# A change to a kernel

A Trainium2 kernel in raw Bass. Each change is traced through the code before it is run; then its result is given, and at the end why.

## The inputs

The reference program's inputs, by name, type and shape:

~~~text
L0_attn_data: float32 [4, 512, 512]
L0_attn_mask: int32 [512, 512]
L0_attn_weight: float32 [512, 512]
L0_attn_bias: float32 [512]
L0_ffn_c1_w: float32 [16, 512]
L0_ffn_c2_w: float32 [1792, 16]
L0_ffn_w1: float32 [1792, 512]
L0_ffn_w2t: float32 [1792, 512]
L1_attn_Wqkv: float32 [512, 384]
L1_attn_bqkv: float32 [384]
L1_attn_Wo: float32 [128, 512]
L1_attn_bo: float32 [512]
L1_ffn_base_w: float32 [512, 512]
L1_ffn_base_b: float32 [512]
L1_ffn_A: float32 [64, 512]
L1_ffn_B: float32 [16, 512, 64]
L1_ffn_router_w: float32 [16, 512]
~~~

## The kernel

This version passes the check below. Parts that the changes do not touch are left out, as marked.

~~~python
from contextlib import ExitStack
import concourse.bass as bass
import numpy as np
from concourse import mybir
P = 128
BANK = 512
ALU = mybir.AluOpType
ACT = mybir.ActivationFunctionType
AX = mybir.AxisListType
F32 = mybir.dt.float32
F32R = mybir.dt.float32r
BF16 = mybir.dt.bfloat16
# ... lines 13 to 32 left out
    out: bass.AP,
    experts: int,
):
# ... lines 36 to 42 stand in the diff
    SEG = 32
    KD = D // P
    TT = S // P
    CH = B
    PIECES = -(-INTER // BANK)
    PW = [min(BANK, INTER - p * BANK) for p in range(PIECES)]
    KE = E * R // P
# ... lines 50 to 55 left out
    x_rows = x_in.rearrange("b (t p) d -> b p t d", p=P)
# ... lines 57 to 64 left out
    with ctx:
        def sem(name):
            return ctx.enter_context(nc.semaphore(name))
# ... lines 68 to 70 left out
            def take(self, name, shape, dt=F32):
                t = nc.alloc_sbuf_tensor_at(name, shape, dt, offset=self.end)
                size = int(np.prod(shape[1:])) * mybir.dt.size(dt)
                self.end += -(-size // 32) * 32
                return t
        def raw_at(name, shape, offset):
            return nc.alloc_sbuf_tensor_at(name, shape, F32, offset=offset)
        def phase(at):
            return -(-at // BANK) * BANK
        few = Span(-(-nc.sbuf_base // 64) * 64)
        ident = few.take("ident", [P, P])
        ident_bf = few.take("ident_bf", [P, P], BF16)
        restart = few.take("restart", [P, BANK], BF16)
        restart_e = few.take("restart_e", [P, TT * E])
# ... lines 85 to 90 stand in the diff
        comb = few.take("comb", [P, TT, E])
        gate_p = few.take("gate_p", [P, TT, E])
        is_top = few.take("is_top", [P, TT, E])
        top_cnt = few.take("top_cnt", [P, TT, E])
        top_w = few.take("top_w", [P, 2, TT, E])
        row_a = few.take("row_a", [P, TT])
        top_p = few.take("top_p", [P, 2, TT])
        s_max = few.take("s_max", [P, TT])
        s_neg = few.take("s_neg", [P, TT])
        p_sum = few.take("p_sum", [P, TT])
        p_inv = few.take("p_inv", [P, TT])
        seg_top = few.take("seg_top", [P, BANK // SEG])
        both = Span(phase(few.end))
        x_tile = both.take("x_tile", [P, TT, D])
# ... lines 105 to 107 left out
        xT_hi = both.take("xT_hi", [P, KD, S], F32R)
        xT_lo = both.take("xT_lo", [P, KD, S], F32R)
# ... lines 110 to 112 left out
        c1_stack = span_c.take("c1_stack", [P, KD, P], F32R)
        c1_nat = span_c.take("c1_nat", [P, KD, RANK])
        span_s = Span(phase(span_c.end))
        ws_hi = span_s.take("ws_hi", [P, KD, D], F32R)
        ws_raw = raw_at("ws_raw", [P, KD, D], span_s.end)
        ws_lo = span_s.take("ws_lo", [P, KD, D], F32R)
# ... lines 119 to 126 left out
        w1_hi_t = span_1h.take("w1_hi_t", [P, IT, KD, P], F32R)
        span_1l = Span(span_1h.end)
        w1_raw = raw_at("w1_raw", [P, IT, KD, P], span_1l.end)
        w1_lo_t = span_1l.take("w1_lo_t", [P, IT, KD, P], F32R)
# ... lines 131 to 136 left out
        base_hi = next_1h.take("base_hi", [P, KD, D], F32R)
        base_raw = raw_at("base_raw", [P, KD, D], next_1l.end)
        base_lo = next_1l.take("base_lo", [P, KD, D], F32R)
# ... lines 140 to 142 left out
        prod_hi = next_1h.take("prod_hi", [P, KE, S], F32R)
        prod = raw_at("prod", [P, KE, S], next_1l.end)
        prod_lo = next_1l.take("prod_lo", [P, KE, S], F32R)
# ... lines 146 to 148 left out
        b_hi = next_2h.take("b_hi", [P, KE, D], F32R)
        b_raw = raw_at("b_raw", [P, KE, D], next_2l.end)
        b_lo = next_2l.take("b_lo", [P, KE, D], F32R)
        pT_hi = next_2h.take("pT_hi", [P, TT, S], F32R)
        pT_lo = next_2l.take("pT_lo", [P, TT, S], F32R)
# ... lines 154 to 170 left out
        probs = rest_t.take("probs", [P, TT, S])
# ... lines 172 to 175 left out
        v_lo = rest_t.take("v_lo", [P, TT, DH], F32R)
        assert max(phase(max(span_t.end, before_h.end)) + D * 4, rest_t.end) <= nc.sbuf_usable_end
        banks = [ctx.enter_context(nc.psum_tensor(f"bank{i}", [P, BANK], F32)) for i in range(8)]
# ... lines 179 to 185 stand in the diff
        ld_moments = sem("ld_moments")
        ld_res = sem("ld_res")
        st_rows = sem("st_rows")
        ld_c1 = sem("ld_c1")
# ... lines 190 to 192 left out
        ld_w1 = [sem(f"ld_w1_{i}") for i in range(IT)]
# ... lines 194 to 200 left out
        c1_zero = sem("c1_zero")
        c1_hi = sem("c1_hi")
        c1_split = sem("c1_split")
        c2_zero = sem("c2_zero")
        c2_hi = sem("c2_hi")
        c2_split = sem("c2_split")
        ws_hi_done = sem("ws_hi_done")
        ws_split = sem("ws_split")
        w1_hi = sem("w1_hi")
        w1_lo = sem("w1_lo")
        w2_hi = sem("w2_hi")
        w2_lo = sem("w2_lo")
        mask_sum = sem("mask_sum")
        mask_cnt = sem("mask_cnt")
        mask_on = sem("mask_on")
# ... lines 216 to 221 stand in the diff
        xn_ready = sem("xn_ready")
        xT_tr = sem("xT_tr")
        xT_hi_done = sem("xT_hi_done")
# ... lines 225 to 238 left out
        up_done = sem("up_done")
# ... lines 240 to 277 left out
        p_hi_done = sem("p_hi_done")
        p_split = sem("p_split")
# ... lines 280 to 286 left out
        y_read = sem("y_read")
        o_done = sem("o_done")
        o_read = sem("o_read")
        end_y_done = sem("end_y_done")
# ... lines 291 to 298 left out
        def transpose_rows(pe, g, tt):
            pe.wait_ge(xn_ready, g * TT + tt + 1)
# ... lines 301 to 304 left out
        def rows_hi(act, g, tt):
            act.wait_ge(xT_tr, (0 if opens(g) else g - CH + 1) * TT + tt + 1)
            nc.scalar.activation(xT_hi[:, :, tt * P:(tt + 1) * P],
                                 rows_bank(g, tt)[:].rearrange("p (k t) -> p k t", k=KD), ACT.Copy).then_inc(xT_hi_done, 1)
        def rows_lo(dve, g, tt):
            dve.wait_ge(xT_hi_done, g * TT + tt + 1)
            cols = slice(tt * P, (tt + 1) * P)
            nc.vector.tensor_tensor(xT_lo[:, :, cols], rows_bank(g, tt)[:].rearrange("p (k t) -> p k t", k=KD),
                                    xT_hi[:, :, cols].bitcast(F32), ALU.subtract).then_inc(xT_done, 1)
        def rows_stats(dve, g, tt):
            if tt == 0:
                dve.wait_ge(ld_x, g * 16 + 16)
            nc.vector.bn_stats(bn[:, tt, :], x_tile[:, tt, :]).then_inc(stats_in, 1)
        def rows_moments():
            for tt in range(TT):
# ... lines 320 to 341 stand in the diff
            act.wait_ge(xn_ready, g * KD + k + 1)
            nc.scalar.activation(xT_hi[:, k, :], x_tile[:, k, :], ACT.Copy).then_inc(xT_hi_done, 1)
        def turned_lo(dve, g, k):
            dve.wait_ge(xT_hi_done, g * KD + k + 1)
            nc.vector.tensor_tensor(xT_lo[:, k, :], x_tile[:, k, :], xT_hi[:, k, :].bitcast(F32), ALU.subtract).then_inc(xT_done, 1)
        def gate(gp, g, tt):
            gp.wait_ge(silu_done, g * TT + tt + 1)
            nc.gpsimd.tensor_tensor(g_tile[:, tt, :], g_tile[:, tt, :], s_tile[:, tt, :], ALU.mult).then_inc(s_free, 1)
            if tt == 0:
                gp.wait_ge(ld_res, g * 16 + 16)
            gp.wait_ge(s_free, g * TT + tt + 1 + TT)
            nc.gpsimd.tensor_tensor(g_tile[:, tt, :], g_tile[:, tt, :], x_res[:, tt, :], ALU.add).then_inc(rows_done, 1)
        def half(i):
            return slice(i * D // 2, (i + 1) * D // 2)
        def rows(tt):
            return slice(tt * P, (tt + 1) * P)
# ... lines 358 to 361 left out
        def three(dst, pairs, start=True, stop=True):
            mms = [(a, b) for ah, al, bh, bl in pairs for a, b in ((ah, bh), (ah, bl), (al, bh))]
            for n, (a, b) in enumerate(mms):
                last = nc.tensor.matmul(dst, a, b, start=(start and n == 0), stop=(stop and n == len(mms) - 1))
            return last
# ... lines 367 to 369 left out
        c2_f = first[:].bitcast(F32).rearrange("p a t n -> p (a t n)")[:, 0:INTER]
        C2_PARTS = [slice(0, BANK), slice(BANK, INTER)]
        up = [banks[0], banks[1]]
        acc = [banks[2 + tt] for tt in range(TT)]
        sel = banks[6]
        mask_bank = banks[5]
# ... lines 376 to 406 stand in the diff
                sp.dma_start(w2_raw[:, it - 2], w2[it - 2]).then_inc(ld_w2[it - 2], 16)
                if it == 4:
                    sp.dma_start(bias_a[:], b_s0.rearrange("(a n) -> a n", a=1).to_broadcast([P, D])).then_inc(ld_bias, 16)
            def turn(c, p, tt):
                sp.wait_ge(sel_count, c * NSEL + p * TT + tt + 1)
                sp.sem_inc(turns, 1)
                sp.dma_start_transpose(first[:, p % 2, 0:PW[p] // P, rows(tt)], counts[:, tt, 0:PW[p]])\
# ... lines 414 to 417 left out
            def next_b(i):
                part = slice(i * KE // 2, (i + 1) * KE // 2)
                sp.wait_ge(down_done, (CH - 1) * IT + part.stop)
                sp.dma_start(b_raw[:, part, :], lora_b[:, part, :]).then_inc(ld_b[i], 16)
            def next_rows(c, source):
                sp.wait_ge(xT_done, c * TT + TT)
                sp.dma_start(x_tile[:], source).then_inc(ld_x, 16)
                sp.dma_start(x_res[:], x_rows[c]).then_inc(ld_res, 16)
            def next_row(c, tt):
                if tt:
                    sp.wait_ge(stats_in, (c + 1) * TT + tt)
                else:
# ... lines 430 to 436 stand in the diff
            def moments_in(c):
                sp.wait_ge(st_moments, c * 32 + 32)
                sp.dma_start(bias_b[:], moments[0:1, :].to_broadcast([P, S])).then_inc(ld_moments, 16)
                sp.dma_start(row[:], moments[1:2, :].to_broadcast([P, S])).then_inc(ld_moments, 16)
            def chunk(c, source, last):
# ... lines 442 to 454 left out
                if last:
                    sp.wait_ge(s_biased, CH * TT)
                    sp.dma_start(bias_a[:], bo.rearrange("(a n) -> a n", a=1).to_broadcast([P, D])).then_inc(ld_bo, 16)
                    sp.wait_ge(xn_ready, CH * TT)
# ... lines 459 to 461 left out
                for tt in range(TT):
# ... lines 463 to 465 left out
                    if last and tt == 0:
                        sp.wait_ge(up_done, (CH - 1) * IT + KD + 1)
# ... lines 468 to 505 left out
            def rows_after(c, source):
                sp.wait_ge(xT_done, (c + CH) * TT + TT)
                sp.dma_start(x_tile[:], source).then_inc(ld_x, 16)
# ... lines 509 to 535 left out
            for i in range(2):
                sp.wait_ge(end_done, i + 1)
                sp.dma_start(out_rows[CH - 1][:, TT - 1, half(i)], g_tile[:, TT - 1, half(i)]).then_inc(st_out, 16)
            sp.wait_ge(st_out, CH * TT * 16 + 16)
        @block.gpsimd
        def _(gp):
            gp.memset(ident[:], 0.0).then_inc(consts_gp, 1)
            gp.memset(ident_bf[:], 0.0).then_inc(consts_gp, 1)
            gp.memset(neg_half[:], -0.5).then_inc(consts_gp, 1)
            gp.memset(eps[:], EPS).then_inc(consts_gp, 1)
            gp.wait_ge(consts_gp, 4)
            for m in (ident, ident_bf):
# ... lines 548 to 554 stand in the diff
            def w2_rest(it):
                gp.wait_ge(w2_hi, it + 1)
                nc.gpsimd.tensor_tensor(w2_lo_t[:, it, :], w2_raw[:, it, :], w2_hi_t[:, it, :].bitcast(F32),
                                        ALU.subtract).then_inc(w2_lo, 1)
            w1_rest(0)
            w1_rest(1)
            gp.wait_ge(c2_split, 2)
            for it in range(2, IT + 2):
                if it == 9:
                    rows_rstd(gp, 1)
# ... lines 565 to 567 left out
            gp.wait_ge(ld_bias, 16)
            nc.gpsimd.tensor_scalar(bias_a[:], bias_a[:], 0.5, 1.0, ALU.mult, ALU.mult).then_inc(half_bias, 1)
            gp.wait_ge(half_bias, 1)
            def head(c):
                for tt in range(TT):
                    gp.wait_ge(s0_read, c * TT + tt + 1)
                    nc.gpsimd.tensor_tensor(s_tile[:, tt, :], s_tile[:, tt, :], bias_a[:], ALU.add).then_inc(s_biased, 1)
            def next_layer():
                gp.wait_ge(wqkv_hi_done, 2)
                for k in range(KD):
                    nc.gpsimd.tensor_tensor(wqkv_lo[:, k, :], wqkv_raw[:, k, :], wqkv_hi[:, k, :].bitcast(F32),
                                            ALU.subtract).then_inc(wqkv_split, 1)
                nc.gpsimd.tensor_tensor(a_lo[:], a_raw[:], a_hi[:].bitcast(F32),
                                        ALU.subtract).then_inc(wqkv_split, 1)
                gp.wait_ge(ld_bo, 16)
                nc.gpsimd.tensor_scalar(bias_a[:], bias_a[:], 0.5, 1.0, ALU.mult, ALU.mult).then_inc(bo_half, 1)
                for k in range(KD):
                    gp.wait_ge(base_hi_done, k + 1)
                    nc.gpsimd.tensor_tensor(base_lo[:, k, :], base_raw[:, k, :], base_hi[:, k, :].bitcast(F32),
                                            ALU.subtract).then_inc(base_split, 1)
                gp.wait_ge(base_hi_done, KD + 1)
                nc.gpsimd.tensor_tensor(wo_lo[:], wo_raw[:], wo_hi[:].bitcast(F32),
                                        ALU.subtract).then_inc(base_split, 1)
            def next_b(ks):
                for k in ks:
                    gp.wait_ge(b_hi_done, k + 1)
# ... lines 594 to 629 left out
        def _(act):
# ... lines 631 to 662 left out
            def next_b(i):
                act.wait_ge(ld_b[i // 2], 16)
                for k in range(2 * i, 2 * i + 2):
                    nc.scalar.activation(b_hi[:, k, :], b_raw[:, k, :], ACT.Copy).then_inc(b_hi_done, 1)
            def body(c, first, last):
                for it in range(IT):
                    act.wait_ge(up_done, c * IT + it + 1)
                    if it:
                        act.wait_ge(h_split, c * IT + it)
                    nc.scalar.activation(h[:], up[it % 2][:], ACT.Relu).then_inc(relu_done, 1)
                    if first:
                        if it == 0:
                            for k in range(KD):
                                act.wait_ge(ws0_masked, k + 1)
                                nc.scalar.activation(ws_hi[:, k, :], ws_raw[:, k, :], ACT.Copy).then_inc(ws_hi_done, 1)
# ... lines 678 to 692 left out
                    nc.scalar.activation(h_hi[:, it % 2, :], h[:], ACT.Copy).then_inc(h_hi_done, 1)
                for tt in range(TT):
                    if last:
                        rows_hi(act, CH, tt)
                    else:
                        turned_hi(act, c + 1, tt)
                    if last and tt % 2:
                        next_b(2 + tt // 2)
                act.wait_ge(down_done, c * IT + IT)
# ... lines 702 to 714 stand in the diff
            t_round(0)
            w1_round(1)
            nc.scalar.activation(c2_stack[:, C2_PARTS[1]], c2_f[:, C2_PARTS[1]], ACT.Copy).then_inc(c2_hi, 1)
# ... lines 718 to 723 left out
            def probs_exp(c, tt):
                act.wait_ge(neg_max, c * TT + tt + 1)
                act.wait_ge(silu_done, (c + CH - 1) * TT + tt + 1)
                nc.scalar.activation(probs[:, tt, :], sc[tt % 2][:], ACT.Exp, bias=s_neg[:, tt:tt + 1], scale=QK_SCALE,
                                     accum_out=p_sum[:, tt:tt + 1]).then_inc(exp_done, 1)
            def prods_hi(c, kt):
                act.wait_ge(prod_done, c * KE + kt + 1)
# ... lines 731 to 737 stand in the diff
            def chunk(c, is_first, last):
                act.wait_ge(proj_done, c * 4 + 1)
                nc.scalar.activation(logits, pj[0][R:R + E, :], ACT.Copy).then_inc(logits_out, 1)
                for j in range(EPT):
                    last_read = nc.scalar.activation(res[j * R:(j + 1) * R, :], pj[0][0:R, :], ACT.Copy)
# ... lines 743 to 747 left out
                for j, src in enumerate((pj[1], sc[0], sc[1])):
                    if j == 2:
                        act.wait_ge(comb_tr, c + 1)
                        nc.scalar.activation(combT[0:E, :], tr[0][0:E, :], ACT.Copy).then_inc(comb_out, 1)
                    act.wait_ge(proj_done, c * 4 + j + 2)
                    nc.scalar.activation(qkv[:, j, :], src[:], ACT.Identity, bias=bqkv_col[:, j:j + 1]).then_inc(proj_read, 1)
                    if j < 2:
                        act.wait_ge(proj_read, c * 4 + j + 2)
                        nc.scalar.activation(qk_hi[:, j, :], qkv[:, j, :], ACT.Copy).then_inc(qk_hi_done, 1)
# ... lines 757 to 772 stand in the diff
                for tt in range(3):
                    gate_tanh(c, tt)
                if not last:
                    for tt in range(TT):
                        rows_hi(act, c + CH + 1, tt)
                    gate_tanh(c, 3)
                else:
                    for i in range(2):
                        act.wait_ge(end_g, i + 1)
                        nc.scalar.activation(probs[:, TT - 1, half(i)], g_tile[:, TT - 1, half(i)], ACT.Tanh,
                                             scale=0.5).then_inc(end_tanh, 1)
            chunk(0, True, False)
            with act.Fori(1, CH - 1) as c:
                chunk(c, False, False)
            chunk(CH - 1, False, True)
# ... lines 788 to 817 stand in the diff
            dve.wait_ge(consts_dve, 7)
            with nc.allow_low_precision(reason="counts of ones"):
                nc.vector.reduce_sum(row_cnt[:, 0:KD * MB].rearrange("p (k n) -> p k n", k=KD),
                                     mask_nat[:].rearrange("p k (n s) -> p k n s", s=SEG), AX.X).then_inc(mask_sum, 1)
            def c2_rest(i):
                dve.wait_ge(c2_hi, i + 1)
                part = c2_stack[2 * Q:3 * Q, C2_PARTS[i]]
                nc.vector.tensor_tensor(part, c2_f[2 * Q:3 * Q, C2_PARTS[i]], part.bitcast(F32),
                                        ALU.subtract).then_inc(c2_split, 1)
            def t_rest(c):
                dve.wait_ge(t_hi, c + 1)
                nc.vector.tensor_tensor(t_stack[Q:2 * Q, :], sel[Q:2 * Q, :], t_stack[Q:2 * Q, :].bitcast(F32),
                                        ALU.subtract).then_inc(t_split, 1)
# ... lines 831 to 843 left out
            def select_count(c, p, tt):
# ... lines 845 to 851 left out
                nc.vector.tensor_tensor_scan(kept[:, tt, 0:PW[p]], restart[:, 0:PW[p]], eq[:, 0:PW[p]], 0.0,
                                             ALU.mult, ALU.add).then_inc(sel_count, 1)
# ... lines 854 to 857 left out
            def body(c, last):
                for it in range(IT):
# ... lines 860 to 870 left out
                    nc.vector.scalar_tensor_tensor(h[:], which, 1.0, h[:], ALU.is_equal, ALU.mult).then_inc(h_masked, 1)
                    if last and IT - 8 <= it < IT - 4:
                        rows_stats(dve, c + 1, it - (IT - 8))
                    if last and it == IT - 4:
                        dve.wait_ge(stats_in, (c + 1) * TT + TT)
                    if not last and it in (1, 2, 3, 4):
# ... lines 877 to 882 stand in the diff
                    nc.vector.tensor_tensor(h_lo[:, it % 2, :], h[:], h_hi[:, it % 2, :].bitcast(F32),
                                            ALU.subtract).then_inc(h_split, 1)
                    if it == 0:
                        select_count(c, 1, 0)
                    if it == (IT - 4 if last else 5):
# ... lines 888 to 897 stand in the diff
                    else:
                        turned_lo(dve, c + 1, tt)
                for tt in range(TT):
                    dve.wait_ge(tanh_done, c * TT + tt + 1)
                    nc.vector.scalar_tensor_tensor(g_tile[:, tt, :], g_tile[:, tt, :], 1.0, acc[tt][:],
                                                   ALU.add, ALU.mult).then_inc(silu_done, 1)
            c2_rest(0)
            t_rest(0)
            dve.wait_ge(mask_cnt, 1)
# ... lines 907 to 920 stand in the diff
            for tt in range(1, TT):
                select(0, 0, tt)
# ... lines 923 to 931 left out
            def route(c):
# ... lines 933 to 961 left out
                step(v.tensor_tensor(top_w[:, 0], top_w[:, 0], top_w[:, 1], ALU.add))
                step(v.scalar_tensor_tensor(comb[:], top_w[:, 0], SCALING, wide(row_a), ALU.mult, ALU.mult))
                assert steps[0] == NROUTE
            def score_peak(c, tt):
# ... lines 966 to 968 left out
                nc.vector.tensor_scalar(s_neg[:, tt:tt + 1], s_max[:, tt:tt + 1], -QK_SCALE, None, ALU.mult).then_inc(neg_max, 1)
            def prods(c, kt):
                dve.wait_ge(ld_spread[kt // KG], c * EPT * 16 + EPT * 16)
# ... lines 972 to 978 stand in the diff
                if tt == 0:
                    dve.wait_ge(g_free, c + CH + 1)
                nc.vector.tensor_tensor(g_tile[:, tt, :], y[tt][:], bias_b[:], ALU.add).then_inc(y_read, 1)
            def s_out(c, tt):
# ... lines 983 to 986 left out
                nc.vector.scalar_tensor_tensor(s_tile[:, tt, :], sc[(tt + 1) % 2][:], p_inv[:, tt:tt + 1], bias_a[:],
                                               ALU.mult, ALU.add).then_inc(o_read, 1)
            def silu(c, tt):
                dve.wait_ge(tanh_done, (c + CH) * TT + tt + 1)
                nc.vector.scalar_tensor_tensor(g_tile[:, tt, :], probs[:, tt, :], 1.0, g_tile[:, tt, :],
                                               ALU.add, ALU.mult).then_inc(silu_done, 1)
            def end_tile(c):
# ... lines 994 to 997 left out
                for i in range(2):
                    g, s, t = g_tile[:, tt, half(i)], s_tile[:, tt, half(i)], probs[:, tt, half(i)]
                    dve.wait_ge(end_y_done, i + 1)
                    nc.vector.tensor_tensor(g, y_end[i][:, half(i)], bias_b[:, half(i)], ALU.add).then_inc(end_g, 1)
                    dve.wait_ge(end_g, i + 1)
                    nc.vector.tensor_tensor(s, s, g, ALU.mult).then_inc(end_gs, 1)
                    dve.wait_ge(end_gs, i + 1)
                    dve.wait_ge(end_tanh, i + 1)
                    nc.vector.scalar_tensor_tensor(g, t, 1.0, s, ALU.add, ALU.mult).then_inc(end_silu, 1)
                    dve.wait_ge(end_silu, i + 1)
                    nc.vector.tensor_tensor(g, g, x_res[:, tt, half(i)], ALU.add).then_inc(end_done, 1)
            def chunk(c, is_first, last):
# ... lines 1010 to 1012 left out
                for j in range(2):
                    dve.wait_ge(qk_hi_done, c * 2 + j + 1)
                    nc.vector.tensor_tensor(qk_lo[:, j, :], qkv[:, j, :], qk_hi[:, j, :].bitcast(F32),
                                            ALU.subtract).then_inc(qk_split, 1)
# ... lines 1017 to 1024 left out
                nc.vector.tensor_tensor(v_lo[:], tr[1][:].rearrange("p (t d) -> p t d", t=TT), v_hi[:].bitcast(F32),
                                        ALU.subtract).then_inc(v_split, 1)
                if not last:
                    dve.wait_ge(stats_in, (c + CH + 1) * TT + TT)
                score_peak(c, 1)
# ... lines 1030 to 1043 stand in the diff
                prods(c, 6)
                prods(c, 7)
                dve.wait_ge(exp_done, c * TT + TT)
                nc.vector.reciprocal(p_inv[:], p_sum[:]).then_inc(inv_step, 1)
                dve.wait_ge(inv_step, c * 2 + 1)
                nc.vector.tensor_scalar(p_inv[:], p_inv[:], 0.5, None, ALU.mult).then_inc(inv_step, 1)
                dve.wait_ge(a_hi_done, c + 1)
                nc.vector.tensor_tensor(at_lo[:], sc[0][:], at_hi[:].bitcast(F32), ALU.subtract).then_inc(a_split, 1)
# ... lines 1052 to 1070 left out
        def _(pe):
# ... lines 1072 to 1095 left out
            def up_product(c, it, early=False):
                if it >= 2:
                    pe.wait_ge(relu_done, c * IT + it - 1)
                elif not early:
                    pe.wait_ge(s0_read, c * TT + TT - 1 + it)
                pe.wait_ge(w1_lo, it + 1)
                three(up[it % 2][:], [(w1_hi_t[:, it, k, :], w1_lo_t[:, it, k, :], xT_hi[:, k, :], xT_lo[:, k, :])
                                      for k in range(KD)]).then_inc(up_done, 1)
# ... lines 1104 to 1153 left out
            def keep_going(n):
                for _ in range(n):
                    nc.tensor.matmul(banks[7][:], restart[:, 0:P], restart[:], start=True, stop=True)
            pe.wait_ge(restart_in, 2)
            keep_going(WARM[0])
            pe.wait_ge(consts_gp, 6)
            for tt in range(TT):
# ... lines 1161 to 1174 stand in the diff
            for tt in range(TT):
                s_product(0, tt, True)
                if tt < TT - 1:
# ... lines 1178 to 1190 left out
            def base(c, tt, k0=0, k1=KD):
                if k0 == 0:
                    pe.wait_ge(y_read, c * TT + tt + 1)
                    if tt < 2:
                        pe.wait_ge(proj_read, c * 4 + tt + 1)
                three(y[tt][:], [(xT_hi[:, k, rows(tt)], xT_lo[:, k, rows(tt)], base_hi[:, k, :], base_lo[:, k, :])
                                     for k in range(k0, k1)], start=(k0 == 0), stop=False)
            def lora(c, tt, k0, k1):
                for k in range(k0, k1):
                    if tt == 0:
                        pe.wait_ge(prod_split, c * KE + k + 1)
                    last = three(y[tt][:], [(prod_hi[:, k, rows(tt)], prod_lo[:, k, rows(tt)], b_hi[:, k, :], b_lo[:, k, :])],
# ... lines 1203 to 1226 stand in the diff
                    pe.wait_ge(o_read, c * TT + TT + tt - 1)
                three(sc[(tt + 1) % 2][:], [(at_hi[:, rows(tt)], at_lo[:, rows(tt)], wo_hi[:], wo_lo[:])]).then_inc(o_done, 1)
            def chunk(c, is_first, last_chunk):
# ... lines 1230 to 1233 left out
                three(pj[0][0:R + E, :], [(a_hi[:, k, :], a_lo[:, k, :], xT_hi[:, k, :], xT_lo[:, k, :])
                                          for k in range(KD)]).then_inc(proj_done, 1)
                for j, dst in enumerate((pj[1], sc[0], sc[1])):
                    if is_first and j == 1:
                        pe.wait_ge(silu_done, CH * TT)
                    if j == 1:
                        pe.wait_ge(o_read, c * TT + TT)
                    d = slice(j * DH, (j + 1) * DH)
# ... lines 1242 to 1249 stand in the diff
                        routed.then_inc(route_in, 1)
                        three(dst[:], parts[2:], start=False).then_inc(proj_done, 1)
                    elif j == 1:
                        three(dst[:], parts).then_inc(proj_done, 1)
                    else:
                        three(dst[:], parts[0:2], stop=False)
                        pe.wait_ge(route_step, c * NROUTE + NROUTE)
                        three(dst[:], parts[2:3], start=False, stop=False)
                        for tt in range(TT):
                            combined = nc.tensor.transpose(tr[0][0:E, rows(tt)], comb[:, tt, :], ident[:])
                        combined.then_inc(comb_tr, 1)
                        three(dst[:], parts[3:], start=False).then_inc(proj_done, 1)
# ... lines 1262 to 1265 left out
                base(c, 0, 0, 1)
                pe.wait_ge(proj_read, c * 4 + 4)
                for tt in range(TT):
                    last = nc.tensor.transpose(tr[1][:, rows(tt)], qkv[:, 2, rows(tt)], ident[:])
                last.then_inc(v_tr, 1)
                scores(c, 1)
                base(c, 0, 1, KD)
                scores(c, 2)
                base(c, 1, 0, 2)
# ... lines 1275 to 1294 stand in the diff
                lora(c, 1, 0, KE)
                project(c, 1)
                lora(c, 2, 0, KE)
                project(c, 2)
                if last_chunk:
# ... lines 1300 to 1302 left out
                else:
                    pe.wait_ge(y_read, c * TT + TT + 2)
# ... lines 1305 to 1316 left out
def kernel(**inputs):
    import concourse.bacc as bacc
    from concourse.bass_utils import run_bass_kernel_spmd
    x, w1, w2 = (np.asarray(inputs[n]) for n in ("L0_attn_data", "L0_ffn_w1", "L0_ffn_w2t"))
    D = x.shape[-1]
# ... lines 1322 to 1327 stand in the diff
    laid = {
        "x": x,
        "x_turned": x.transpose(0, 2, 1).reshape(x.shape[0], KD, P, -1).transpose(0, 2, 1, 3),
        "mask": by_k(np.asarray(inputs["L0_attn_mask"])),
# ... lines 1332 to 1338 stand in the diff
        "bqkv": np.asarray(inputs["L1_attn_bqkv"]),
        "wo": np.asarray(inputs["L1_attn_Wo"]),
        "bo": np.asarray(inputs["L1_attn_bo"]),
        "base_w": by_k(np.asarray(inputs["L1_ffn_base_w"])),
        "base_b": np.asarray(inputs["L1_ffn_base_b"]),
# ... lines 1344 to 1352 left out
    shape = arrays["in_x"].shape
# ... lines 1354 to 1357 left out
~~~

## The check

Each version is built for the chip and then run in the instruction-level simulator with its race detector on. The run must end, and the outputs must be finite and agree with the reference within bounds. A version can fail by a data race, a semaphore race, a deadlock, NaN or inf, wrong values, a read of memory that it has not written, or a refusal by the build. The simulator fills memory that was never written with NaN and refuses most reads of bytes that still belong to an earlier tile.

## Change 1, to the kernel above

~~~diff
--- before.py
+++ after.py
@@ -36,7 +36,7 @@
     B, S, D = x_in.shape
     IT = w1.shape[0]
     INTER = IT * P
-    RANK = c2_w.shape[0]
+    RANK = c1_w.shape[2]
     DH = wo.shape[0]
     E = experts
     R = a_w.shape[2] - E
@@ -85,6 +85,7 @@
         neg_half = few.take("neg_half", [P, TT])
         eps = few.take("eps", [P, TT])
         bn = few.take("bn", [P, TT, 6])
+        shift = few.take("shift", [P, TT])
         mean_var = few.take("mean_var", [P, TT, 2])
         rstd = few.take("rstd", [P, TT])
         bqkv_col = few.take("bqkv_col", [P, 3])
@@ -179,7 +180,7 @@
         consts_gp = sem("consts_gp")
         consts_dve = sem("consts_dve")
         restart_in = sem("restart_in")
-        ld_x_first = sem("ld_x_first")
+        ld_x_first = [sem(f"ld_x_first_{tt}") for tt in range(TT - 1)]
         ld_x = sem("ld_x")
         ld_row = sem("ld_row")
         st_moments = sem("st_moments")
@@ -216,6 +217,9 @@
         ws0_masked = sem("ws0_masked")
         half_bias = sem("half_bias")
         stats_in = sem("stats_in")
+        stats_first = sem("stats_first")
+        neg_mean = sem("neg_mean")
+        rstd_first = sem("rstd_first")
         stats = sem("stats")
         rstd_step = sem("rstd_step")
         shifted = sem("shifted")
@@ -320,22 +324,23 @@
                 last = nc.vector.bn_aggr(mean_var[:, tt, :], bn[:, tt, :])
             last.then_inc(stats, 1)
         def rows_rstd(gp, g):
-            gp.wait_ge(stats, g + 1)
+            gp.wait_ge(stats, g)
             nc.gpsimd.tensor_tensor(rstd[:], mean_var[:, :, 1], eps[:], ALU.add).then_inc(rstd_step, 1)
-            gp.wait_ge(rstd_step, g * 2 + 1)
+            gp.wait_ge(rstd_step, g * 2 - 1)
             nc.gpsimd.tensor_tensor(rstd[:], rstd[:], neg_half[:], ALU.pow).then_inc(rstd_step, 1)
         def rows_norm(dve, g, tts=range(TT)):
-            dve.wait_ge(rstd_step, g * 2 + 2)
+            dve.wait_ge(rstd_step, g * 2)
             for tt in tts:
                 nc.vector.tensor_scalar(x_tile[:, tt, :], x_tile[:, tt, :], mean_var[:, tt, 0:1],
                                         rstd[:, tt:tt + 1], ALU.subtract, ALU.mult).then_inc(xn_ready, 1)
         def turned_stats(dve, g, tt):
             dve.wait_ge(ld_row, ((g - 1) * TT + tt + 1) * 16)
             nc.vector.bn_stats(bn[:, tt, :], row[:]).then_inc(stats_in, 1)
-        def turned_norm(dve, g, k):
+        def turned_shift(dve, g, k):
             dve.wait_ge(ld_moments, g * 2 * 16)
             dve.wait_ge(ld_x, g * 16 + 16)
             nc.vector.tensor_tensor(x_tile[:, k, :], x_tile[:, k, :], bias_b[:], ALU.subtract).then_inc(shifted, 1)
+        def turned_scale(dve, g, k):
             dve.wait_ge(shifted, (g - 1) * KD + k + 1)
             nc.vector.tensor_tensor(x_tile[:, k, :], x_tile[:, k, :], row[:], ALU.mult).then_inc(xn_ready, 1)
         def turned_hi(act, g, k):
@@ -376,31 +381,29 @@
         first_bank = banks[7][:].bitcast(BF16)[:, 0:S]
         first_counts = [counts, first[:, 1]]
         NSEL = PIECES * TT
-        WARM = (28, 4)
+        WARM = (12, 2, 4)
         MB = D // SEG
         logits = qkv[R:R + E, 2, :]
         pj = [banks[0], banks[1]]
         y = [banks[tt] for tt in range(TT)]
-        y_end = [banks[3], banks[1]]
+        y_end = [banks[3], banks[6]]
         KG = KE // 4
         sc = [banks[4], banks[5]]
         tr = [banks[6], banks[7]]
+        pt = [banks[6], banks[7], banks[4], banks[5]]
         NROUTE = 18
         block = ctx.enter_context(nc.Block())
         @block.sync
         def _(sp):
-            for q in range(2):
-                sp.dma_start(x_tile[:, 2 * q:2 * q + 2, :], x_rows[0][:, 2 * q:2 * q + 2, :])\
-                    .then_inc(ld_x if q else ld_x_first, 16)
-                if q == 0:
-                    sp.dma_start(c1_nat[:], c1_w).then_inc(ld_c1, 16)
+            for tt in range(TT):
+                sp.dma_start(x_tile[:, tt, :], x_rows[0][:, tt, :]).then_inc(ld_x if tt == TT - 1 else ld_x_first[tt], 16)
+            for it in range(2):
+                sp.dma_start(w1_raw[:, it], w1[it]).then_inc(ld_w1[it], 16)
             sp.dma_start(mask_nat[:], mask).then_inc(ld_mask, 16)
-            sp.wait_ge(c2_zero, 1)
+            sp.wait_ge(c2_zero, 4)
             for q in range(4):
                 sp.dma_start(c2_f[q * Q:q * Q + RANK, :], c2_w).then_inc(ld_c2, 16)
-            sp.dma_start(w1_raw[:, 0], w1[0]).then_inc(ld_w1[0], 16)
             sp.dma_start(ws_raw[:], w_s0).then_inc(ld_ws0, 16)
-            sp.dma_start(w1_raw[:, 1], w1[1]).then_inc(ld_w1[1], 16)
             for it in range(2, IT + 2):
                 if it < IT:
                     sp.dma_start(w1_raw[:, it], w1[it]).then_inc(ld_w1[it], 16)
@@ -430,7 +433,7 @@
                     sp.wait_ge(xn_ready, c * TT + TT)
                 sp.dma_start(row[:], x_rows[c + 1][:, tt, :]).then_inc(ld_row, 16)
             def moments_out(c):
-                sp.wait_ge(rstd_step, c * 2 + 4)
+                sp.wait_ge(rstd_step, c * 2 + 2)
                 with nc.allow_non_contiguous_dma(reason="one column for each tile"):
                     sp.dma_start(moments_of[0], mean_var[:, :, 0]).then_inc(st_moments, 16)
                     sp.dma_start(moments_of[1], rstd[:]).then_inc(st_moments, 16)
@@ -548,7 +551,14 @@
                 gp.affine_select(out=m[:], in_=m[:], compare_op=ALU.not_equal, fill=1.0, base=0,
                                  pattern=[[-1, P]], channel_multiplier=1).then_inc(consts_gp, 1)
             gp.sem_inc(s_free, TT)
-            rows_rstd(gp, 0)
+            for tt in range(TT):
+                one = slice(tt, tt + 1)
+                gp.wait_ge(neg_mean, tt + 1)
+                nc.gpsimd.tensor_tensor(rstd[:, one], mean_var[:, tt, 1:2], eps[:, one], ALU.add).then_inc(rstd_first, 1)
+                gp.wait_ge(rstd_first, 3 * tt + 1)
+                nc.gpsimd.tensor_tensor(rstd[:, one], rstd[:, one], neg_half[:, one], ALU.pow).then_inc(rstd_first, 1)
+                gp.wait_ge(rstd_first, 3 * tt + 2)
+                nc.gpsimd.tensor_tensor(shift[:, one], shift[:, one], rstd[:, one], ALU.mult).then_inc(rstd_first, 1)
             def w1_rest(it):
                 gp.wait_ge(w1_hi, it + 1)
                 nc.gpsimd.tensor_tensor(w1_lo_t[:, it], w1_raw[:, it], w1_hi_t[:, it].bitcast(F32), ALU.subtract).then_inc(w1_lo, 1)
@@ -702,13 +712,31 @@
                 act.wait_ge(g_free, c + 1)
                 for tt in range(TT):
                     nc.scalar.activation(g_tile[:, tt, :], acc[tt][:], ACT.Tanh, scale=0.5).then_inc(tanh_done, 1)
+            def first_norm(tt):
+                act.wait_ge(rstd_first, 3 * tt + 3)
+                nc.scalar.activation(x_tile[:, tt, :], x_tile[:, tt, :], ACT.Identity, bias=shift[:, tt:tt + 1],
+                                     scale=rstd[:, tt:tt + 1]).then_inc(xn_ready, 1)
+            nc.scalar.dma_start(c1_nat[:], c1_w).then_inc(ld_c1, 16)
+            act.wait_ge(consts_gp, 4)
+            nc.scalar.activation(s_neg[:], eps[:], ACT.Identity)
+            act.wait_ge(restart_in, 2)
+            quarter = INTER // 4
+            for q in range(4):
+                nc.scalar.activation(c2_f[:, q * quarter:(q + 1) * quarter], restart[:, 0:quarter], ACT.Copy,
+                                     scale=0.0).then_inc(c2_zero, 1)
             act.wait_ge(ld_c1, 16)
             act.wait_ge(c1_zero, 1)
             for q in range(4):
                 last_hi = nc.scalar.activation(c1_stack[:, :, q * Q:q * Q + RANK], c1_nat[:], ACT.Copy)
             last_hi.then_inc(c1_hi, 1)
-            for tt in range(TT):
-                rows_hi(act, 0, tt)
+            first_norm(0)
+            first_norm(1)
+            rows_hi(act, 0, 0)
+            first_norm(2)
+            rows_hi(act, 0, 1)
+            first_norm(3)
+            rows_hi(act, 0, 2)
+            rows_hi(act, 0, 3)
             w1_round(0)
             act.wait_ge(ld_c2, 4 * 16)
             nc.scalar.activation(c2_stack[:, C2_PARTS[0]], c2_f[:, C2_PARTS[0]], ACT.Copy).then_inc(c2_hi, 1)
@@ -731,7 +759,7 @@
                 nc.scalar.activation(prod_hi[:, kt, :], prod[:, kt, :], ACT.Copy).then_inc(prod_hi_done, 1)
             def probs_hi(c, kt):
                 act.wait_ge(p_tr, c * TT + kt + 1)
-                nc.scalar.activation(pT_hi[:, kt, :], tr[kt % 2][:], ACT.Copy).then_inc(p_hi_done, 1)
+                nc.scalar.activation(pT_hi[:, kt, :], pt[kt][:], ACT.Copy).then_inc(p_hi_done, 1)
             def gate_tanh(c, tt):
                 act.wait_ge(y_read, (c + 1) * TT + tt + 1)
                 nc.scalar.activation(probs[:, tt, :], g_tile[:, tt, :], ACT.Tanh, scale=0.5).then_inc(tanh_done, 1)
@@ -757,16 +785,19 @@
                 probs_exp(c, 0)
                 act.wait_ge(v_tr, c + 1)
                 nc.scalar.activation(v_hi[:], tr[1][:].rearrange("p (t d) -> p t d", t=TT), ACT.Copy).then_inc(v_hi_done, 1)
-                for tt in range(1, TT):
-                    probs_exp(c, tt)
-                for kt in range(3):
+                probs_exp(c, 1)
+                probs_exp(c, 2)
+                prods_hi(c, 0)
+                prods_hi(c, 1)
+                probs_exp(c, 3)
+                for kt in range(2, 4):
                     prods_hi(c, kt)
                 probs_hi(c, 0)
                 probs_hi(c, 1)
-                prods_hi(c, 3)
+                prods_hi(c, 4)
                 probs_hi(c, 2)
                 probs_hi(c, 3)
-                for kt in range(4, KE):
+                for kt in range(5, KE):
                     prods_hi(c, kt)
                 act.wait_ge(pv_done, c + 1)
                 nc.scalar.activation(at_hi[:], sc[0][:], ACT.Copy).then_inc(a_hi_done, 1)
@@ -788,30 +819,28 @@
         @block.vector
         def _(dve):
             nc.vector.memset(restart[:], 2.0).then_inc(restart_in, 1)
-            nc.vector.memset(restart_e[:], 2.0).then_inc(consts_dve, 1)
+            nc.vector.memset(c1_stack[:].bitcast(F32), 0.0).then_inc(c1_zero, 1)
             dve.wait_ge(restart_in, 1)
             nc.vector.memset(restart[:].rearrange("p (s n) -> p s n", n=SEG)[:, :, 0:1], 0.0).then_inc(restart_in, 1)
-            nc.vector.memset(c2_f, 0.0).then_inc(c2_zero, 1)
-            nc.vector.memset(c1_stack[:].bitcast(F32), 0.0).then_inc(c1_zero, 1)
+            nc.vector.memset(restart_e[:], 2.0).then_inc(consts_dve, 1)
             nc.vector.memset(seg_ones, 0.0).then_inc(consts_dve, 1)
-            dve.wait_ge(consts_dve, 2)
+            nc.vector.memset(comb[:], 0.0).then_inc(consts_dve, 1)
+            dve.wait_ge(consts_dve, 3)
             nc.vector.memset(restart_e[:].rearrange("p (s n) -> p s n", n=E)[:, :, 0:1], 0.0).then_inc(consts_dve, 1)
             for q in range(4):
                 nc.vector.memset(g_tile[q * Q:(q + 1) * Q, 0, q * Q:(q + 1) * Q], 1.0).then_inc(consts_dve, 1)
             dve.sem_inc(y_read, TT)
             dve.sem_inc(o_read, TT)
+            for tt in range(TT):
+                dve.wait_ge(ld_x if tt == TT - 1 else ld_x_first[tt], 16)
+                nc.vector.bn_stats(bn[:, tt, :], x_tile[:, tt, :]).then_inc(stats_in, 1)
+                dve.wait_ge(stats_in, tt + 1)
+                nc.vector.bn_aggr(mean_var[:, tt, :], bn[:, tt, :]).then_inc(stats_first, 1)
+                dve.wait_ge(stats_first, tt + 1)
+                nc.vector.tensor_scalar(shift[:, tt:tt + 1], mean_var[:, tt, 0:1], -1.0, None, ALU.mult).then_inc(neg_mean, 1)
             dve.wait_ge(c1_hi, 1)
             lo_rows = c1_stack[:, :, 3 * Q:3 * Q + RANK]
             nc.vector.tensor_tensor(lo_rows, c1_nat[:], lo_rows.bitcast(F32), ALU.subtract).then_inc(c1_split, 1)
-            dve.wait_ge(ld_x_first, 16)
-            for tt in range(2):
-                nc.vector.bn_stats(bn[:, tt, :], x_tile[:, tt, :]).then_inc(stats_in, 1)
-            dve.wait_ge(ld_x, 16)
-            for tt in range(2, TT):
-                nc.vector.bn_stats(bn[:, tt, :], x_tile[:, tt, :]).then_inc(stats_in, 1)
-            dve.wait_ge(stats_in, TT)
-            rows_moments()
-            rows_norm(dve, 0)
             for tt in range(TT):
                 rows_lo(dve, 0, tt)
             dve.wait_ge(ld_mask, 16)
@@ -877,6 +906,8 @@
                         turned_stats(dve, c + 1, it - 1)
                     if not last and it == 5:
                         dve.wait_ge(stats_in, (c + 1) * TT + TT)
+                    if not last and IT - 5 <= it < IT - 1:
+                        turned_shift(dve, c + 1, it - (IT - 5))
                     if it == 0:
                         select_largest(c, 1, 0)
                     dve.wait_ge(h_hi_done, c * IT + it + 1)
@@ -888,10 +919,8 @@
                         rows_moments()
                     if last and it == IT - 2:
                         rows_norm(dve, c + 1)
-                    if not last and IT - 4 <= it < IT - 1:
-                        turned_norm(dve, c + 1, it - (IT - 4))
-                    if not last and it == IT - 2:
-                        turned_norm(dve, c + 1, KD - 1)
+                    if not last and IT - 5 <= it < IT - 1:
+                        turned_scale(dve, c + 1, it - (IT - 5))
                 for tt in range(TT):
                     if last:
                         rows_lo(dve, c + 1, tt)
@@ -907,14 +936,17 @@
             nc.vector.tensor_scalar(on[:, 0:KD * MB], mask_bank[:, 0:KD * MB], 0.0, None, ALU.is_gt).then_inc(mask_on, 1)
             dve.wait_ge(mask_on, 1)
             dve.wait_ge(ld_ws0, 16)
+            def ws_rest(k):
+                dve.wait_ge(ws_hi_done, k + 1)
+                nc.vector.tensor_tensor(ws_lo[:, k, :], ws_raw[:, k, :], ws_hi[:, k, :].bitcast(F32),
+                                        ALU.subtract).then_inc(ws_split, 1)
             for k in range(KD):
                 part = ws_raw[:, k, :].rearrange("p (n s) -> p n s", s=SEG)
                 nc.vector.tensor_tensor(part, part, on[:, k * MB:(k + 1) * MB][:, :, None].to_broadcast([P, MB, SEG]),
                                         ALU.mult).then_inc(ws0_masked, 1)
-            for k in range(KD):
-                dve.wait_ge(ws_hi_done, k + 1)
-                nc.vector.tensor_tensor(ws_lo[:, k, :], ws_raw[:, k, :], ws_hi[:, k, :].bitcast(F32),
-                                        ALU.subtract).then_inc(ws_split, 1)
+                if k:
+                    ws_rest(k - 1)
+            ws_rest(KD - 1)
             select_largest(0, 0, 0)
             c2_rest(1)
             select_count(0, 0, 0)
@@ -972,7 +1004,7 @@
                 nc.vector.tensor_tensor(prod[:, kt, :], prod[:, kt, :], res[:], ALU.mult).then_inc(prod_done, 1)
             def probs_lo(c, kt):
                 dve.wait_ge(p_hi_done, c * TT + kt + 1)
-                nc.vector.tensor_tensor(pT_lo[:, kt, :], tr[kt % 2][:], pT_hi[:, kt, :].bitcast(F32),
+                nc.vector.tensor_tensor(pT_lo[:, kt, :], pt[kt][:], pT_hi[:, kt, :].bitcast(F32),
                                         ALU.subtract).then_inc(p_split, 1)
             def y_out(c, tt):
                 dve.wait_ge(y_done, c * TT + tt + 1)
@@ -1030,14 +1062,15 @@
                 if not last:
                     rows_moments()
                 score_peak(c, 2)
+                prods(c, 0)
+                prods(c, 1)
                 score_peak(c, 3)
                 if not last:
                     rows_norm(dve, c + CH + 1)
-                for kt in range(4):
+                for kt in range(2, 5):
                     prods(c, kt)
                 probs_lo(c, 0)
                 probs_lo(c, 1)
-                prods(c, 4)
                 prods(c, 5)
                 probs_lo(c, 2)
                 probs_lo(c, 3)
@@ -1161,14 +1194,17 @@
                 if tt == TT - 1:
                     pe.wait_ge(xT_done, 1)
                 transpose_rows(pe, 0, tt)
-            keep_going(WARM[1])
+                keep_going(WARM[1 if tt < TT - 1 else 2])
             pe.wait_ge(c1_split, 1)
             pe.wait_ge(xT_done, TT)
             rank_product()
+            pe.wait_ge(w1_lo, 1)
+            parts = [(w1_hi_t[:, 0, k, :], w1_lo_t[:, 0, k, :], xT_hi[:, k, :], xT_lo[:, k, :]) for k in range(KD)]
+            three(up[0][:], parts[0:2], stop=False)
             pe.wait_ge(mask_sum, 1)
             nc.tensor.matmul(mask_bank[:, 0:KD * MB], seg_ones, row_cnt[:, 0:KD * MB],
                              start=True, stop=True).then_inc(mask_cnt, 1)
-            up_product(0, 0, True)
+            three(up[0][:], parts[2:], start=False).then_inc(up_done, 1)
             pe.wait_ge(c2_split, 1)
             select(0, 0, 0)
             up_product(0, 1, True)
@@ -1203,24 +1239,27 @@
                                  start=False, stop=(k == KE - 1))
                 if k1 == KE:
                     last.then_inc(y_done, 1)
+            def end_base(c, i):
+                tt, cols = TT - 1, half(i)
+                if i == 0:
+                    pe.wait_ge(y_read, c * TT + TT)
+                else:
+                    pe.wait_ge(p_split, c * TT + TT)
+                three(y_end[i][:, cols], [(xT_hi[:, k, rows(tt)], xT_lo[:, k, rows(tt)], base_hi[:, k, cols], base_lo[:, k, cols])
+                                          for k in range(KD)], stop=False)
             def end_half(c, i):
                 tt, cols = TT - 1, half(i)
-                pe.wait_ge(y_read, c * TT + TT + 2 * i)
                 three(y_end[i][:, cols],
-                      [(xT_hi[:, k, rows(tt)], xT_lo[:, k, rows(tt)], base_hi[:, k, cols], base_lo[:, k, cols])
-                       for k in range(KD)]
-                      + [(prod_hi[:, k, rows(tt)], prod_lo[:, k, rows(tt)], b_hi[:, k, cols], b_lo[:, k, cols])
-                         for k in range(KE)]).then_inc(end_y_done, 1)
+                      [(prod_hi[:, k, rows(tt)], prod_lo[:, k, rows(tt)], b_hi[:, k, cols], b_lo[:, k, cols])
+                       for k in range(KE)], start=False).then_inc(end_y_done, 1)
             def probs_transpose(c, kt):
                 if kt == 0:
                     pe.wait_ge(comb_out, c + 1)
                     pe.wait_ge(exp_done, c * TT + TT)
                 elif kt == 1:
                     pe.wait_ge(v_split, c + 1)
-                else:
-                    pe.wait_ge(p_split, c * TT + kt - 1)
-                for tt in range(TT):
-                    last = nc.tensor.transpose(tr[kt % 2][:, rows(tt)], probs[:, tt, rows(kt)], ident[:])
+                for tt in range(TT):
+                    last = nc.tensor.transpose(pt[kt][:, rows(tt)], probs[:, tt, rows(kt)], ident[:])
                 last.then_inc(p_tr, 1)
             def project(c, tt):
                 if tt >= 2:
@@ -1242,8 +1281,11 @@
                     parts = [(wqkv_hi[:, k, d], wqkv_lo[:, k, d], xT_hi[:, k, :], xT_lo[:, k, :]) for k in range(KD)]
                     if j == 0:
                         three(dst[:], parts[0:1], stop=False)
+                        w_h, w_l, x_h, x_l = parts[1]
+                        nc.tensor.matmul(dst[:], w_h, x_h, start=False, stop=False)
+                        nc.tensor.matmul(dst[:], w_h, x_l, start=False, stop=False)
                         pe.wait_ge(logits_out, c + 1)
-                        three(dst[:], parts[1:2], start=False, stop=False)
+                        nc.tensor.matmul(dst[:], w_l, x_h, start=False, stop=False)
                         for tt in range(TT):
                             routed = nc.tensor.transpose(tr[0][:, tt * E:(tt + 1) * E], logits[:, rows(tt)],
                                                          ident[R:R + E, R:R + E])
@@ -1275,20 +1317,20 @@
                 scores(c, 3)
                 base(c, 1, 2, KD)
                 base(c, 2)
-                probs_transpose(c, 0)
-                probs_transpose(c, 1)
-                if not last_chunk:
-                    base(c, 3, 0, 2)
-                probs_transpose(c, 2)
-                probs_transpose(c, 3)
-                if not last_chunk:
-                    base(c, 3, 2, KD)
+                for kt in range(TT):
+                    probs_transpose(c, kt)
+                if last_chunk:
+                    end_base(c, 0)
+                else:
+                    base(c, 3)
                 if is_first:
                     pe.wait_ge(b_split, KE)
                 lora(c, 0, 0, 4)
                 pe.wait_ge(p_split, c * TT + TT)
                 three(sc[0][:], [(v_hi[:, k, :], v_lo[:, k, :], pT_hi[:, k, :], pT_lo[:, k, :])
                                  for k in range(TT)]).then_inc(pv_done, 1)
+                if last_chunk:
+                    end_base(c, 1)
                 lora(c, 0, 4, KE)
                 pe.wait_ge(a_split, c + 1)
                 project(c, 0)
@@ -1322,6 +1364,7 @@
     KD, IT = D // P, w1.shape[0] // P
     def by_k(w):
         return w.T.reshape(KD, P, -1).transpose(1, 0, 2)
+    c2 = np.asarray(inputs["L0_ffn_c2_w"])
     lora_b = np.asarray(inputs["L1_ffn_B"])
     E, _, R = lora_b.shape
     a_w = np.concatenate([np.asarray(inputs["L1_ffn_A"]), np.asarray(inputs["L1_ffn_router_w"])])
@@ -1332,7 +1375,7 @@
         "w_s0": by_k(np.asarray(inputs["L0_attn_weight"])),
         "b_s0": np.asarray(inputs["L0_attn_bias"]),
         "c1_w": by_k(np.asarray(inputs["L0_ffn_c1_w"])),
-        "c2_w": np.asarray(inputs["L0_ffn_c2_w"]).T,
+        "c2_w": c2.T,
         "w1": w1.reshape(IT, P, KD, P).transpose(0, 3, 2, 1),
         "w2": w2.reshape(IT, P, D),
         "wqkv": np.asarray(inputs["L1_attn_Wqkv"]).reshape(KD, P, -1).transpose(1, 0, 2),
~~~

### Trace

1. Inventory, in diff order.
 - RANK comes from `c1_w.shape[2]`; a new `shift` [P, TT] sits in `few`.
 - `ld_x_first` becomes three semaphores; `stats_first`, `neg_mean`, `rstd_first` are new.
 - `rows_rstd`, `rows_norm` and `moments_out` drop one generation from their `stats`/`rstd_step` counts.
 - `turned_norm` splits into `turned_shift` and `turned_scale`.
 - `WARM` has three entries, `y_end[1]` is bank 6, `pt` is banks 6, 7, 4, 5.
 - SP loads x per tile, moves w1[0] and w1[1] forward, and waits `c2_zero` 4.
 - GpSimd computes rstd and shift per tile.
 - ACT loads c1, zeroes `c2_f`, normalises x and interleaves `rows_hi`; its probs/prods order changes.
 - DVE reorders memsets, adds `comb`, runs per-tile stats, interleaves `ws_rest` and moves `prods` 0, 1.
 - PE adds warm matmuls between the transposes, splits up product 0, adds `end_base`, and drops the `p_split` waits in `probs_transpose`.
 - Host: `c2` is only named.

2. First-row statistics. DVE waits `ld_x_first[0..2]`, then `ld_x` 16 for tile 3. `stats_in` reaches tt+1 before `bn_aggr`, `stats_first` tt+1 before `shift` is written, and `neg_mean` follows. GpSimd waits `neg_mean` tt+1, and its three writes take `rstd_first` 3tt+1, +2, +3, with a wait before each dependent read. ACT waits 3tt+3. For tt=3 that is 10, 11, 12. Every byte of `shift` and `rstd` is written before ACT reads it; the [P,1] operands lie in SBUF.

3. Do later generations still count correctly? Generation 0 no longer touches `stats` or `rstd_step`. At g=1 `rows_moments` makes `stats` 1, `rows_rstd(1)` waits 1, then `rstd_step` 1, and ends at 2. `rows_norm(g)` waits 2g, and `moments_out(0)` waits 2. `stats_in` still holds TT after generation 0, so `(c + 1) * TT + TT` matches.

4. `xn_ready` now has two producers. Could a DVE increment of g=1 meet a wait meant for ACT? DVE passes `rows_lo(0, 3)` only after `xT_hi_done` 4, which ACT raises after `first_norm(3)`. The four ACT increments therefore come first.

5. Can ACT's interleaving stall? `rows_hi(0,0)` needs the transpose of tile 0, which needs `xn_ready` 1. PE's tile 3 needs `xT_done` 1, thus `rows_lo(0,0)`, which needs `xT_hi_done` 1 and DVE past `c1_hi`. ACT raises `c1_hi` before `first_norm(0)`. There is no cycle.

6. `consts_dve` now totals 8: restart_e, seg_ones, comb, restart_e again, four diagonal blocks. The retained `dve.wait_ge(consts_dve, 7)` covers only seven. Is the q=3 block exposed to PE's `seg_ones` matmul? DVE afterwards issues `bn_stats` and waits on its `stats_in`. The VectorE queue is strict FIFO, and the DRAIN rule of the Trainium skill's VectorE page keeps a next op from starting until the pipe empties, though it says the drain alone does not make an immediate read-after-write safe. Here several waited completions lie between, and PE waits `mask_sum`, raised by a still later DVE instruction. The stale constant leaves no gap. The zero-then-one overwrites are covered by the new wait of 3.

7. `c2_f` zeroing: ACT waits `restart_in` 2, reads finite 2s and 0s with `scale=0.0`, and writes four quarters. `first` supplies the INTER columns already used. `restart` is 512 wide, so a quarter fits if INTER is at most 2048; the declaration of `first` is left out. SP waits all four. ACT reads `eps` after `consts_gp` 4, by when its memset is done.

8. Warm matmuls between transposes write bank 7. Is a rows bank there? `rows_bank` is left out. The old code ran `keep_going` right after tile 3 without waiting for tiles 1 to 3 to be read, so those are not in bank 7. Tile 3 waits for tile 0's release, which fits sharing tile 0's bank. No printed line shows a conflict.

9. Split up product: `w1_lo` 1 and `xT_done` TT precede it. Bank 0 stays open while the mask matmul goes to bank 5, so zero regions differ. `w1_round(0)` does not need the mask. No cycle.

10. `ws_rest(k-1)` after mask k: ACT waits `ws0_masked` k+1 for each k, and DVE waits `ws_hi_done` k. ACT reaches this after `up_done` 1, which needs nothing of DVE beyond `mask_sum`. It proceeds.

11. `turned_shift` runs at `IT - 5` to `IT - 2`, k 0 to 3. It waits `ld_moments`, which needs `rows_moments` of iteration 5. If IT were 10, the shift at iteration 5 would precede the moments and hang. IT's value is not printed; a three-piece INTER such as IT=11 gives iteration 6. Then the chain is DVE 5, `rows_rstd(gp, 1)`, `moments_out`, `moments_in`, shift. In the first body GpSimd reaches `it == 9` after its preceding w1/w2 items, whose ACT rounds sit in lines left out, as does SP's turn order. This remains the least visible place. `turned_scale` waits `shifted` (g-1)*KD+k+1, which matches.

12. `probs_transpose`: kt=2, 3 now write banks 4, 5. Could scores still be read there? kt=0 waits `exp_done` c*TT+TT, so every exp has read them, and each exp follows `neg_max` from DVE's peak read. Banks 6 and 7 wait `comb_out` and `v_split`. P·V into bank 4 waits `p_split` c*TT+TT, and `project(c, 0)` into bank 5 comes after it. All reads of `pt` are past.

13. ACT/DVE order: DVE does prods 0, 1 between peaks 2 and 3; ACT does exp 2, prods_hi 0, 1, exp 3. Then DVE prods 2 to 4, and ACT prods_hi 2, 3 before probs_hi 0, 1. ACT prods_hi 4 precedes probs_hi 2, and DVE has done 4 and 5 before probs_lo 2. Each wait is met. Does early `prod_hi[:, 0]` overwrite what chunk c-1's tile 3 still reads, since exp 3's `silu_done` wait is now later? ACT has already waited `proj_done` of chunk c, raised by matmuls after those reads; the TensorE page says MATMULs complete in program order. That protects it.

14. `end_base(c, 0)` uses bank 3 after `y_read` c*TT+TT. `end_base(c, 1)` uses bank 6 after `p_split` c*TT+TT, so `probs_lo(0)` has finished. Nothing printed writes bank 6 before `end_half(1)`. Its `start=False` continues the open sum, and `lora` 0 has waited `prod_split`. The split of `parts[1]` keeps the same three products.

15. Weighing: counts, bank reuse and orders close on printed lines. The riskiest new access is the transposes into banks 4 and 5, closed by `pe.wait_ge(exp_done, c * TT + TT)`. The residual doubt is a hang through the earlier `turned_shift`. The expected result is a pass.

Verdict before the run: it passes the check (chance of passing: 77 in 100).

### Result

The version passed the check. It also gave the right result on a Trainium2 chip.

## Why change 1 passed

A near version deadlocked:

~~~text
DeadlockException: Deadlock detected!
simulate(): machine quiescent with 10 timeline(s) still parked — deadlock:
  Core 0: ACT waits for DVE, DVE waits for SP, SP waits for PL, PL waits for ACT.
  The program has branches, so an instruction said to be still to come may never run.
  Core 0: ACT is stuck at I-1158 (Activation, kernel.py:682): h_split (Sem199) is 9 and must be >= 10. DVE I-2008 (TensorTensor, kernel.py:914) would add 1, but comes 2 instructions after I-2005, where DVE is stuck; 32 more instructions would add to it.
[cut]
~~~

From that version to this one:

~~~diff
--- before.py
+++ after.py
@@ -434,5 +434,5 @@
                 sp.dma_start(row[:], x_rows[c + 1][:, tt, :]).then_inc(ld_row, 16)
             def moments_out(c):
-                sp.wait_ge(rstd_step, c * 2 + 4)
+                sp.wait_ge(rstd_step, c * 2 + 2)
                 with nc.allow_non_contiguous_dma(reason="one column for each tile"):
                     sp.dma_start(moments_of[0], mean_var[:, :, 0]).then_inc(st_moments, 16)
@@ -1281,6 +1281,10 @@
                     parts = [(wqkv_hi[:, k, d], wqkv_lo[:, k, d], xT_hi[:, k, :], xT_lo[:, k, :]) for k in range(KD)]
                     if j == 0:
-                        three(dst[:], parts[0:2], stop=False)
+                        three(dst[:], parts[0:1], stop=False)
+                        w_h, w_l, x_h, x_l = parts[1]
+                        nc.tensor.matmul(dst[:], w_h, x_h, start=False, stop=False)
+                        nc.tensor.matmul(dst[:], w_h, x_l, start=False, stop=False)
                         pe.wait_ge(logits_out, c + 1)
+                        nc.tensor.matmul(dst[:], w_l, x_h, start=False, stop=False)
                         for tt in range(TT):
                             routed = nc.tensor.transpose(tr[0][:, tt * E:(tt + 1) * E], logits[:, rows(tt)],
~~~

The change takes generation 0 off `rstd_step`, so every wait on that counter must fall by two. `rows_rstd(gp, 1)` now leaves it at 2. SP's `sp.wait_ge(rstd_step, c * 2 + 2)` at c = 0 asks for exactly 2, and then stores the moments and lets `moments_in` load them, which raises the `ld_moments` that DVE's `turned_shift` waits for.

The near version differs in that line and in where PE's `logits_out` wait stands among the j == 0 products, whose order is the same. Its line kept `c * 2 + 4`, which asks for 4. Only a further `rows_rstd` could supply that, and it lies behind work that this stall blocks. The message fits: ACT waits `h_split` 10 with 9 present, DVE waits for SP, SP for Pool, and Pool for ACT. The message does not print SP's or DVE's wait. Likely they are the `rstd_step` wait in `moments_out` and `ld_moments` in `turned_shift`.

The rule is from the code: a threshold must not exceed the increments that can come before the blocked work. The pass on the chip was reported separately from the simulator's.

The trace in hindsight. Step 3 decided it: it recounted `rstd_step` to 2 and matched `moments_out(0)` with it.

Step 10 is false in "needs nothing of DVE beyond `mask_sum`": PE also waits `c1_split` 1 and `xT_done` TT, both raised by DVE, though earlier on its queue.

Step 6 overstates "keeps a next op from starting until the pipe empties": the VectorE page says an op that is not held starts earlier.

Step 11's chain, the feared hang, is settled by the pass. Its IT = 11 was a guess; the message puts DVE in iteration 9, likely the first shift, which would make IT 14.

Step 8 (`rows_bank`) and step 7 (size of `first`) rested on left-out lines; the pass settles both for the simulator.

To carry over. When a change takes one generation off a counting semaphore, recount every wait on it, on every engine, against the increments that can come before the blocked work, including waits in helpers such as the DMA issuer's.
